# A change to a kernel

A Trainium2 kernel in raw Bass. Each change is traced through the code before it is run; then its result is given, and at the end why.

## The inputs

The reference program's inputs, by name, type and shape:

~~~text
x: float32 [16, 64, 256]
ctx_1024: float32 [16, 1601, 256]
mask_BxS2_bk0: bool [16, 1601]
L0_xattn_g1: float32 [256]
L0_xattn_b1: float32 [256]
L0_xattn_g2: float32 [256]
L0_xattn_b2: float32 [256]
L0_xattn_Wq: float32 [256, 1024]
L0_xattn_Wkv: float32 [256, 2048]
L0_xattn_Wout: float32 [1024, 256]
L0_attn_W_q: float32 [256, 256]
L0_attn_b_q: float32 [256]
L0_attn_W_k: float32 [256, 256]
L0_attn_b_k: float32 [256]
L0_attn_W_v: float32 [256, 256]
L0_attn_b_v: float32 [256]
L0_attn_W_o: float32 [256, 256]
L0_attn_b_o: float32 [256]
L0_ffn_w1: float32 [4, 256, 1024]
L0_ffn_b1: float32 [4, 1024]
L0_ffn_w2: float32 [4, 1024, 256]
L0_ffn_b2: float32 [4, 256]
L0_ffn_wr: float32 [256, 4]
L0_ffn_br: float32 [4]
~~~

## The kernel

This version passes the check below. Parts that the changes do not touch are left out, as marked.

~~~python
from contextlib import ExitStack
import numpy as np
import concourse.bass as bass
from concourse import mybir
ALU = mybir.AluOpType
ACT = mybir.ActivationFunctionType
AX = mybir.AxisListType
F32 = mybir.dt.float32
F32R = mybir.dt.float32r
BF16 = mybir.dt.bfloat16
U8 = mybir.dt.uint8
P = 128
B, L, D = 16, 64, 256
N = 1601
KD = D // P
# ... lines 16 to 18 left out
E4, HID = 4, 1024
HT = HID // P
ROWS = B * L
RT = ROWS // P
CH = 13
# ... lines 24 to 118 left out
class Batch:
    def __init__(self, off, turn=None):
        self.off, self.turn = off, turn
    def lin(self, k, c):
        n = self.off * k + c
        return n if self.turn is None else self.turn * k + n
    def use(self, e):
        if self.turn is None and self.off == 0:
            return USE0[e]
        return self.lin(NUSE, NUSE0 - NUSE + (USE_END if self.off == B else USE)[e])
    def bank(self, e):
        if self.turn is None and self.off == 0:
            return USE0[e] % 2
        return (NUSE0 + (USE_END if self.off == B else USE)[e]) % 2
    def least(self, k, c):
        return self.off * k + c
def wait(eng, sem, batch, k, c):
    assert batch.turn is None or batch.least(k, c) > 0
    if batch.least(k, c) > 0:
        eng.wait_ge(sem, batch.lin(k, c))
# ... lines 139 to 154 left out
def split_pair(pe, out, weights, moving, first, last):
    for n, (a, b) in enumerate(HL3):
        mm = pe.matmul(out, weights(a), moving(b), start=first and n == 0, stop=last and n == 2)
    return mm
class Link:
    def __init__(self, eng, sem, n, each, before):
        self.eng, self.sem, self.n, self.each, self.k = eng, sem, n, each, before
    def __call__(self, ins):
        self.k += 1
        ins.then_inc(self.sem, 1)
        self.eng.wait_ge(self.sem, self.n.lin(self.each, self.k))
class Context:
    def __init__(self, nc, ins, lat_scratch, q_scratch, W, ctx):
        def sb(name, shape, dt):
            return ctx.enter_context(nc.sbuf_tensor(name, shape, dt))
        def sem(name):
            return ctx.enter_context(nc.semaphore(name))
        self.W, self.rows, self.mask = W, ins["ctx"], ins["mask"]
        self.lat_scratch, self.q_scratch = lat_scratch, q_scratch
# ... lines 174 to 196 left out
    def load_rows(self, sp, n, index, g):
# ... lines 198 to 203 left out
        else:
            sp.dma_start(self.raw[L:P, 12, :], self.rows[index, TAIL:LAST, :]).then_inc(self.rows_in[3], 16)
            sp.dma_start(self.raw[0:L, 12, :], self.lat_scratch[index]).then_inc(self.rows_in[3], 16)
    def load_centre(self, sp, n, index):
        wait(sp, self.keys_done, n, 4, 0)
        wait(sp, self.k_full, n, 8, 0)
        sp.dma_start(self.raw[:, 13, :], self.rows[index, LAST, :].partition_broadcast(P)).then_inc(self.rows_in[4], 16)
# ... lines 211 to 214 left out
    def q_block_low(self, dve, n, queries):
        W = self.W
# ... lines 217 to 228 left out
    def q_block_high(self, act, n, queries):
        for h in range(2):
            s = slice(h * L, h * L + L)
            act.activation(self.W["qblk"][s, :, 0, s], queries[s, :, :], ACT.Copy).then_inc(self.qblk_high, 1)
    def mask_bias(self, pool, n):
        bias, mask8 = self.W["bias"], self.mask8
# ... lines 235 to 240 left out
    def deviations(self, pool, n, part):
# ... lines 242 to 244 left out
        link = Link(pool, self.pool_step, n, 18, 9 * part)
# ... lines 246 to 256 left out
        pool.tensor_tensor(self.shift[:, cols], self.rstd[:, cols], negmean, ALU.mult).then_inc(self.rstd_done, 1)
    def centre_key(self, eng, n):
        link = Link(eng, self.centre_step, n, 7, 0)
        wait(eng, self.norm_done, n, 14, 1)
        wait(eng, self.k_full, n, 8, 0)
        link(eng.tensor_tensor(self.xn0[:, :], self.raw[:, 13, :], self.W["g1"][:, :], ALU.mult))
        link(eng.tensor_tensor(self.xn0[:, :], self.xn0[:, :], self.W["b1"][:, :], ALU.add))
    def centre(self, eng, n, g):
        raw, g1 = self.raw, self.W["g1"]
        link = Link(eng, self.centre_step, n, 7, 2 + g)
        if g < 3:
            wait(eng, self.norm_done, n, 14, 4 * g + 5)
            rows = raw[:, 4 * g:4 * g + 4, :]
            link(eng.tensor_tensor(rows, rows, raw[:, 13:14, :].to_broadcast([P, 4, D]), ALU.subtract))
            eng.tensor_tensor(rows, rows, g1[:, :].unsqueeze(1).to_broadcast([P, 4, D]), ALU.mult
                              ).then_inc(self.keys_done, 1)
            return
        wait(eng, self.norm_done, n, 14, 14)
        wait(eng, self.keys_done, n, 4, 3)
        link(eng.tensor_tensor(raw[L:P, 12, :], raw[L:P, 12, :], raw[L:P, 13, :], ALU.subtract))
        link(eng.tensor_tensor(raw[L:P, 12, :], raw[L:P, 12, :], g1[L:P, :], ALU.mult))
        eng.tensor_tensor(raw[0:L, 12, :], raw[0:L, 12, :], self.xn0[0:L, :], ALU.subtract).then_inc(self.keys_done, 1)
        wait(eng, self.keys_done, n, 4, 4)
    def prepare(self, pool, n):
        self.deviations(pool, n, 0)
        self.centre_key(pool, n)
        self.centre(pool, n, 0)
# ... lines 284 to 294 stand in the diff
    wraw = sb("wraw", [P, 3, 2 * INNER], F32)
    wq = sb("wq", [P, KD, 2, INNER], F32R)
    qstage = sb("qstage", [P, B, PAIRS, L], F32)
    g2 = sb("g2", [P, D], F32)
    b2 = sb("b2", [P, D], F32)
    stats = sb("stats0", [P, RT, 6], F32)
    mv = sb("mv", [P, RT, 2], F32)
# ... lines 302 to 306 left out
    bank = [ctx.enter_context(nc.psum_tensor(f"bank0_{n}", [P, 512], F32)) for n in range(4)]
# ... lines 308 to 333 left out
    def _(sp):
        sp.dma_start(x[:, :, :], ins["x"].rearrange("(t p) d -> p t d", p=P)).then_inc(x_in, 16)
        sp.dma_start(g2[:, :], ins["g2"].partition_broadcast(P)).then_inc(g2_in, 16)
        sp.dma_start(b2[:, :], ins["b2x"].partition_broadcast(P)).then_inc(g2_in, 16)
# ... lines 338 to 342 left out
        sp.dma_start(W["g1"][:, :], ins["g1"].partition_broadcast(P)).then_inc(g1_in, 16)
        sp.dma_start(W["b1"][:, :], ins["b1x"].partition_broadcast(P)).then_inc(g1_in, 16)
        sp.dma_start(F.mask8[:, :], F.mask[0, :].partition_broadcast(P)).then_inc(F.mask_in, 16)
# ... lines 346 to 348 left out
        sp.dma_start(F.lat_scratch.rearrange("(t b) l d -> (b l) t d", b=2), lat[:, :, :]).then_inc(lat_out, 16)
# ... lines 350 to 359 left out
    def _(pool):
        chain = [0]
        def link(ins):
            chain[0] += 1
            ins.then_inc(pool0, 1)
            pool.wait_ge(pool0, chain[0])
# ... lines 366 to 377 left out
        pool.tensor_tensor(rboth[:, :], rstd1[:, :], rstd2[:, :], ALU.mult).then_inc(rboth_done, 1)
# ... lines 379 to 387 left out
    def _(dve):
# ... lines 389 to 395 left out
        for t in range(RT):
            dve.wait_ge(mv_done, t + 1)
            dve.scalar_tensor_tensor(out=lat[:, t, :], in0=x[:, t, :], scalar=mv[:, t, 0:1], in1=g2[:, :],
                                     op0=ALU.subtract, op1=ALU.mult).then_inc(scaled, 1)
        dve.wait_ge(rboth_done, 1)
        for t in range(RT):
            dve.wait_ge(scaled, t + 1)
            dve.scalar_tensor_tensor(out=lat[:, t, :], in0=lat[:, t, :], scalar=rboth[:, t:t + 1], in1=b2[:, :],
                                     op0=ALU.mult, op1=ALU.add).then_inc(lat_done, 1)
        for n in range(4):
            dve.wait_ge(high_done, n + 1)
            k, half = n % 2, n // 2
# ... lines 408 to 415 left out
        for g in range(4):
            F.centre(dve, first, g)
            if g in (0, 3):
# ... lines 419 to 421 left out
                dve.tensor_tensor(to[:, :, 1, :], src, to[:, :, 0, :].bitcast(F32), ALU.subtract).then_inc(wl_done, 1)
    @block.scalar
    def _(act):
        act.wait_ge(w_in[0], 16)
        act.activation(splits[0][1][:, :, 0, :], splits[0][0], ACT.Copy).then_inc(wh_done, 1)
        for n in range(4):
            act.wait_ge(bank_full, n + 1)
            k, half = n % 2, n // 2
            act.activation(latT[:, k, 0, half * 512:half * 512 + 512], bank[n][:, :], ACT.Copy).then_inc(high_done, 1)
        between = {5: (13, 0, 1), 6: (2, 3), 7: (4, 5), 8: (6, 7), 9: (8, 9), 10: (10, 11), 11: (12,)}
        for n in range(16):
            t, a = n // 4, 2 * (n % 4)
            act.wait_ge(bank_full, 5 + n)
            act.activation(qstage[:, 4 * t:4 * t + 4, a:a + 2, :].rearrange("p b a l -> p a b l"),
                           bank[n % 4][:, :].rearrange("p (a b l) -> p a b l", a=2, l=L),
                           ACT.Copy, scale=DX ** -0.5).then_inc(q_done, 1)
# ... lines 438 to 443 left out
            if n in (4, 15):
                m = 1 if n == 4 else 2
                act.wait_ge(w_in[m], 16)
                act.activation(splits[m][1][:, :, 0, :], splits[m][0], ACT.Copy).then_inc(wh_done, 1)
    @block.tensor
    def _(pe):
        pe.wait_ge(ident_done, 1)
        for n in range(4):
            k, half = n % 2, n // 2
            pe.wait_ge(lat_done, 4 * half + 4)
            for t in range(4):
                mm = pe.transpose(bank[n][:, t * P:(t + 1) * P], lat[:, 4 * half + t, k * P:(k + 1) * P], W["ident"][:, :])
            mm.then_inc(bank_full, 1)
        pe.wait_ge(wql_done, KD)
        for n in range(16):
# ... lines 459 to 464 left out
            for half in range(2):
                pair = 2 * (n % 4) + half
                for k in range(KD):
                    mm = split_pair(pe, bank[n % 4][:, half * 256:(half + 1) * 256],
                                    lambda q: wq[:, k, q, pair * P:(pair + 1) * P],
                                    lambda q: latT[:, k, q, t * 256:(t + 1) * 256], k == 0, k == KD - 1)
            mm.then_inc(bank_full, 1)
STAGED = (("wout", 0, PAIRS, D), ("wqk", PAIRS * D, KD, 2 * D), ("wvs", (PAIRS + 2 * KD) * D, KD, D))
def staged(stage, at, k, width):
    return stage[:, :, :].rearrange("p c d -> p (c d)")[:, at:at + k * width].rearrange("p (k n) -> p k n", k=k)
def block_1(nc, ins, F, y_scratch, shared, ctx):
    W = shared
    def sb(name, shape, dt):
        return ctx.enter_context(nc.sbuf_tensor(name, shape, dt))
    def ps(name):
        return ctx.enter_context(nc.psum_tensor(name, [P, 512], F32))
    def sem(name):
        return ctx.enter_context(nc.semaphore(name))
    raw, xn0, q_in, mask_in, val_done, score_out = F.raw, F.xn0, F.q_in, F.mask_in, F.val_done, F.score_out
    keys_done, mask_done, qblk_done, t_full, k_full = F.keys_done, F.mask_done, F.qblk_done, F.t_full, F.k_full
# ... lines 485 to 490 left out
    ystage, y_out = W["ystage"], W["y_out"]
# ... lines 492 to 503 left out
    k_high, k_done = sem("k_high"), sem("k_done1")
    x0_next = sem("x0_next")
    x0_done = sem("x0_done")
    val_high = sem("val_high")
    score_full = sem("score_full")
    max_done = sem("max_done")
    exp_done = sem("exp_done")
    rsum_done = sem("rsum_done")
    prob_done = sem("prob_done")
    pv_done = sem("pv_done")
    out_high = sem("out_high")
    out_done = sem("out_done")
    block = ctx.enter_context(nc.Block())
    @block.sync
    def _(sp):
        def load_q_mask(n, index):
            wait(sp, mask_done, n, 2, 0)
            wait(sp, qblk_done, n, 2, 0)
            sp.dma_start(q32[:, :, :], F.q_scratch[index]).then_inc(q_in, 16)
            sp.dma_start(F.mask8[:, :], F.mask[index, :].partition_broadcast(P)).then_inc(mask_in, 16)
        def store_y(b, h, e, index):
            sp.wait_ge(t_done, b.use(e) + 1)
            sp.dma_start(y_scratch[index, :, 4 * h:4 * h + 4, :], ystage[:, h, :, :]).then_inc(y_out[h], 16)
        def step(b, x, y):
            nxt = Batch(b.off + 1, b.turn)
            if b.off == B:
# ... lines 530 to 533 left out
            if ("B",) in y:
                F.load_centre(sp, nxt, nxt.lin(1, 0))
                wait(sp, val_done, nxt, 4, -3)
            if ("Y", 0) in x:
                store_y(b, 0, ("Y", 0), b.lin(1, -1))
# ... lines 539 to 555 left out
    def _(act):
        def half(b, events):
            for e in events:
                kind = e[0]
# ... lines 560 to 562 left out
                if kind == "Y":
                    wait(act, y_out[e[1]], b, 16, -16)
                    act.activation(ystage[0:L, e[1], :, :],
                                   bank[0:L, :].rearrange("p (a x) -> p a x", a=4)[:, :, 0:L], ACT.Copy).then_inc(t_high, 1)
                if kind == "T":
# ... lines 568 to 570 left out
                    act.activation(probT[:, slot, 0, :], bank[:, :], ACT.Copy).then_inc(t_high, 1)
                if kind == "Q":
                    wait(act, score_out, b, 32, 4 * e[1] - 4)
                    act.activation(qkT[:, e[1] % 2, :, 0, :], bank[:, 0:KD * P].rearrange("p (k x) -> p k x", k=KD),
                                   ACT.Copy).then_inc(t_high, 1)
                if kind == "K":
# ... lines 577 to 581 left out
                    if g == 3:
                        wait(act, x0_done, b, 1, 0)
                        act.activation(x0next[:, k:k + 1], bank[:, at + P:at + P + 1], ACT.Copy).then_inc(x0_next, 1)
                    act.activation(keyT[:, k, 0, a * P:z * P], bank[:, at:at + (z - a) * P], ACT.Copy).then_inc(k_high, 1)
# ... lines 586 to 590 left out
                if kind == "O":
# ... lines 592 to 594 left out
                    for k in range(KD):
                        act.activation(outT[:, k, 0, :], o_bank[k][:, :], ACT.Identity, bias=x0T[:, k:k + 1]).then_inc(out_high, 1)
                if kind == "N":
# ... lines 598 to 601 left out
                    act.activation(val[:, a:z, 0, :], raw[:, a:z, :], ACT.Copy).then_inc(val_high, 1)
# ... lines 603 to 610 left out
    def _(dve):
        def half(b, events):
            for e in events:
                kind = e[0]
# ... lines 615 to 617 left out
                if kind == "Y":
                    wait(dve, y_out[e[1]], b, 16, -16)
                    dve.tensor_copy(ystage[L:P, e[1], :, :],
                                    bank[L:P, :].rearrange("p (a x) -> p a x", a=4)[:, :, L:P]).then_inc(t_done, 1)
                if kind == "T":
                    slot, _ = value_bank(min(e[1], 1), e[2])
                    dve.tensor_tensor(probT[:, slot, 1, :], bank[:, :], probT[:, slot, 0, :].bitcast(F32),
                                      ALU.subtract).then_inc(t_done, 1)
                if kind == "Q":
                    dve.tensor_tensor(qkT[:, e[1] % 2, :, 1, :], bank[:, 0:KD * P].rearrange("p (k x) -> p k x", k=KD),
                                      qkT[:, e[1] % 2, :, 0, :].bitcast(F32), ALU.subtract).then_inc(t_done, 1)
                if kind == "K":
# ... lines 630 to 633 left out
                    dve.tensor_tensor(keyT[:, k, 1, a * P:z * P], bank[:, at:at + (z - a) * P],
                                      keyT[:, k, 0, a * P:z * P].bitcast(F32), ALU.subtract).then_inc(k_done, 1)
# ... lines 636 to 639 left out
                        dve.tensor_copy(maxes[:, :, 4:5], W["bias"][:, KEYS:KEYS + 1].unsqueeze(1).to_broadcast([P, PAIRS, 1]))
                    if j == 0:
                        dve.tensor_copy(prob[:, i, KEYS:KEYS + 1], W["bias"][:, KEYS:KEYS + 1])
                    wait(dve, score_full, b, 32, 4 * i + j + 1)
                    s = slice(j * QTR, (j + 1) * QTR)
                    apart(dve.tensor_tensor_reduce(out=prob[:, i, s], in0=s_bank[j][:, 0:QTR], in1=W["bias"][:, s],
                                                   scale=1.0, scalar=NEG, op0=ALU.add, op1=ALU.max,
                                                   accum_out=maxes[:, i, j:j + 1]), mask_done).then_inc(score_out, 1)
# ... lines 648 to 681 left out
    def _(pe):
        ident = W["ident"]
        def half(b, events):
            for e in events:
                kind = e[0]
# ... lines 687 to 762 left out
def constants(nc, ctx):
    return {"stage": ctx.enter_context(nc.sbuf_tensor("stage", [P, CH + 1, D], F32)),
            "ystage": ctx.enter_context(nc.sbuf_tensor("ystage", [P, 2, 4, L], F32)),
            "y_out": [ctx.enter_context(nc.semaphore(f"y_out{h}")) for h in range(2)],
            "self_in": [ctx.enter_context(nc.semaphore(f"self_in{n}")) for n in range(4)],
            "w1_in": ctx.enter_context(nc.semaphore("w1_in")),
            "ident": ctx.enter_context(nc.sbuf_tensor("ident", [P, P], F32)),
            "neghalf": ctx.enter_context(nc.sbuf_tensor("neghalf", [P, 16], F32))}
def shared(nc, ctx):
    def sb(name, shape, dt):
        return ctx.enter_context(nc.sbuf_tensor(name, shape, dt))
    return {
        "g1": sb("g1", [P, D], F32),
        "b1": sb("b1", [P, D], F32),
        "bias": sb("bias", [P, KEYS + 1], BF16),
# ... lines 778 to 781 left out
def block_2(nc, ins, y_scratch, x2, xn2T, W, ctx):
    def sb(name, shape, dt):
        return ctx.enter_context(nc.sbuf_tensor(name, shape, dt))
    def sem(name):
        return ctx.enter_context(nc.semaphore(name))
# ... lines 787 to 889 left out
        for to, name in ((bqk, "bqk"), (bv, "bv"), (bo, "bo")):
            sp.dma_start(to[:, :], ins[name].partition_broadcast(P)).then_inc(c_in, 16)
        sp.dma_start(rot[:, :, :], ins["rot"]).then_inc(c_in, 16)
        for to, name in ((causal, "causal"), (headmask, "headmask"), (vmask, "vmask")):
# ... lines 894 to 956 left out
        link = Chain(pool, own["pool"])
# ... lines 958 to 1002 left out
    def _(dve):
        link = Chain(dve, own["dve"])
        tmp, to = weights[0]
# ... lines 1006 to 1011 left out
        def low(to, src, high, done):
            dve.tensor_tensor(to, src, high.bitcast(F32), ALU.subtract).then_inc(S[done], 1)
        def run(name, t):
# ... lines 1015 to 1052 left out
            if name == "c2":
                dve.wait_ge(S["s_exp"], t + 1)
                link(dve.tensor_reduce(sm[:, z, :], sc[:, z, :, :], AX.X, ALU.add))
                dve.reciprocal(rsm[:, z, :], sm[:, z, :]).then_inc(S["sum_done"], 1)
            if name == "c3":
# ... lines 1058 to 1061 left out
                dve.tensor_tensor(att[:, z, :].rearrange("p (h i) -> p h i", h=H), bank[5][:, 0:D].rearrange("p (h i) -> p h i", h=H),
                                  rsm[:, z, :].unsqueeze(2).to_broadcast([P, H, DH]), ALU.mult).then_inc(S["att_done"], 1)
# ... lines 1064 to 1066 left out
            if name == "d2":
                dve.wait_ge(S["o_full"], t + 1)
                dve.wait_ge(S["x1b_done"], t + 1)
                dve.tensor_tensor(x2[:, t, :], bank[7][:, 0:D], x1[:, t, :], ALU.add).then_inc(S["x2_done"], 1)
# ... lines 1071 to 1085 left out
    def _(pe):
        ident = W["ident"]
        def run(name, t):
# ... lines 1089 to 1157 left out
            if name == "d1":
# ... lines 1159 to 1161 left out
                for k in range(KD):
                    mm = pe.transpose(bank[7][:, k * P:(k + 1) * P], att[:, z, k * P:(k + 1) * P], ident[:, :])
                mm.then_inc(S["attT_full"], 1)
            if name == "d2":
                pe.wait_ge(S["attT_low"], t + 1)
                pe.wait_ge(wl_done, 3)
                for k in range(KD):
                    mm = split_pair(pe, bank[7][:, 0:D], lambda q: attT[:, z, k, q, :], lambda q: wo[:, k, q, :],
                                    k == 0, k == KD - 1)
                mm.then_inc(S["o_full"], 1)
            if name == "d3":
                pe.wait_ge(S["xn2_done"], t + 1)
                for k in range(KD):
# ... lines 1175 to 1181 stand in the diff
        return ctx.enter_context(nc.semaphore(name))
    w1raw = staged(W["stage"], 0, KD, HID)
# ... lines 1184 to 1198 stand in the diff
    br = sb("br", [P, E4], F32)
    logit = sb("logit", [P, RT, E4], F32)
    rank = sb("rank", [P, RT, E4], F32)
# ... lines 1202 to 1263 stand in the diff
        sp.wait_ge(out_done3, 16 * RT)
    @block.scalar
    def _(act):
        def split_w1(e):
            wait(act, w1_in, e, 16, 16)
            wait(act, h_full, e, 16, 0)
# ... lines 1270 to 1300 stand in the diff
            wait(dve, w1_high, e, 1, 1)
# ... lines 1302 to 1378 stand in the diff
        def link(ins):
# ... lines 1380 to 1441 stand in the diff
            x2 = kept.enter_context(nc.sbuf_tensor("x2", [P, RT, D], F32))
            xn2T = kept.enter_context(nc.sbuf_tensor("xn2T", [P, KD, 2, ROWS], F32R))
# ... lines 1444 to 1450 stand in the diff
    def flat(name):
        return np.ascontiguousarray(inputs[name])
    def lay(a):
        return np.ascontiguousarray(a)
    order = np.array([h * 16 + i for h in range(16) for i in (*range(0, 16, 2), *range(1, 16, 2))])
    wkv = flat("L0_xattn_Wkv")
    mask = flat("mask_BxS2_bk0")
    mask = np.concatenate([mask[:, :TAIL].reshape(B, P, CPP).transpose(0, 2, 1).reshape(B, TAIL), mask[:, TAIL:]], 1)
    half = np.arange(8, dtype=np.float32)
    theta = np.float32(1.0) / np.float32(10000.0) ** (half / np.float32(8))
    angle = (np.arange(P) % L).astype(np.float32)[:, None] * theta[None, :]
    parts = np.arange(P)
    arrays = {
        "x": lay(flat("x").reshape(ROWS, D)), "ctx": flat("ctx_1024"), "mask": lay(mask),
# ... lines 1465 to 1470 left out
        "w1": flat("L0_ffn_w1"), "w2": flat("L0_ffn_w2"), "b1": lay(flat("L0_ffn_b1").reshape(E4, HT, P).transpose(0, 2, 1)),
        "b2e": lay(flat("L0_ffn_b2").reshape(-1)), "wr": flat("L0_ffn_wr"), "br": flat("L0_ffn_br"),
# ... lines 1473 to 1476 left out
    }
    nc = bacc.Bacc("TRN2", target_bir_lowering=False, num_devices=1)
    in_map, ins = {}, {}
    for name, a in arrays.items():
        in_map[f"in_{name}"] = a
        ins[name] = nc.dram_tensor(f"in_{name}", a.shape, mybir.dt.from_np(a.dtype), kind="ExternalInput").ap()
    out = nc.dram_tensor("out", (ROWS, D), F32, kind="ExternalOutput").ap()
# ... lines 1484 to 1489 stand in the diff
~~~

## The check

Each version is built for the chip and then run in the instruction-level simulator with its race detector on. The run must end, and the outputs must be finite and agree with the reference within bounds. A version can fail by a data race, a semaphore race, a deadlock, NaN or inf, wrong values, a read of memory that it has not written, or a refusal by the build. The simulator fills memory that was never written with NaN and refuses most reads of bytes that still belong to an earlier tile.

## Change 1, to the kernel above

~~~diff
--- before.py
+++ after.py
@@ -284,11 +284,12 @@
         self.deviations(pool, n, 1)
         for g in range(1, 4):
             self.centre(pool, n, g)
-def block_0(nc, ins, F, W, ctx):
+def block_0(nc, ins, F, W, used, ctx):
     def sb(name, shape, dt):
         return ctx.enter_context(nc.sbuf_tensor(name, shape, dt))
     def sem(name):
-        return ctx.enter_context(nc.semaphore(name))
+        used.append(nc.alloc_semaphore(name))
+        return used[-1]
     x = sb("x0_rows", [P, RT, D], F32)
     lat = sb("lat", [P, RT, D], F32)
     latT = sb("latT", [P, KD, 2, ROWS], F32R)
@@ -1175,7 +1176,9 @@
                     mm = pe.transpose(bank[7][:, k * P:(k + 1) * P], xn2[:, z, k * P:(k + 1) * P], ident[:, :])
                 mm.then_inc(S["xn2T_full"], 1)
         stages(run)
-def block_3(nc, ins, out, x2, xn2T, W, ctx):
+HRING = 8
+GATE_AT = (6, 7)
+def block_3(nc, ins, out, gate_scratch, x2, xn2T, W, ctx):
     def sb(name, shape, dt):
         return ctx.enter_context(nc.sbuf_tensor(name, shape, dt))
     def sem(name):
@@ -1184,15 +1187,19 @@
     w2raw = sb("w2raw", [P, HT, D], F32)
     w1 = sb("w1", [P, KD, 2, HID], F32R)
     w2 = sb("w2", [P, HT, 2, D], F32R)
-    b1 = sb("b1e", [P, HT], F32)
+    b1 = sb("b1e", [P, E4, HT], F32)
     b2 = sb("b2e", [P, E4, D], F32)
-    gb = sb("gb", [P, HT], F32)
-    gbs = sb("gbs", [P, 2, HT, P], F32R)
-    hid = sb("hid", [P, 2, 512], F32)
+    gb = sb("gb", [P, E4, HT], F32)
+    hid = sb("hid", [P, HRING, 512], F32)
     hT = sb("hT", [P, HT, 2, ROWS], F32R)
-    cexp = sb("cexp", [P, D], F32)
+    prod = sb("prod", [P, HT, D], F32)
+    cacc = sb("cacc", [P, D], F32)
     csum = sb("csum", [P, D], F32)
-    ydiff = sb("ydiff", [P, 2, D], F32)
+    ones = sb("ones", [P, P], F32)
+    diag = sb("diag", [P, RT, P], F32)
+    gate_all = sb("gate_all", [P, E4 - 1, ROWS], F32)
+    gate_rows = sb("gate_rows", [E4 * RT, P], F32)
+    ysum = sb("ysum", [P, 2, KD, 512], F32)
     wrraw = sb("wrraw", [P, KD, E4], F32)
     wr = sb("wr", [P, KD, 2, E4], F32R)
     rT = sb("rT", [E4, ROWS], F32)
@@ -1202,62 +1209,69 @@
     cmp = sb("cmp", [P, RT, E4], F32)
     top = sb("top", [P, RT, 1], F32)
     gate = sb("gate", [P, RT, E4], F32)
+    gate_e = sb("gate_e", [P, E4, RT], F32)
     gsum = sb("gsum", [P, RT, 1], F32)
-    gcur = sb("gcur", [P, RT], F32)
     hbank = [ctx.enter_context(nc.psum_tensor(f"hbank{n}", [P, 512], F32)) for n in range(2)]
-    ybank = [ctx.enter_context(nc.psum_tensor(f"ybank{n}", [P, 512], F32)) for n in range(3)]
-    rbank = [ctx.enter_context(nc.psum_tensor(f"rbank{n}", [P, 512], F32)) for n in range(3)]
+    ybank = [[ctx.enter_context(nc.psum_tensor(f"ybank{n}{k}", [P, 512], F32)) for k in range(KD)] for n in range(2)]
+    rbank = [ctx.enter_context(nc.psum_tensor(f"rbank{n}", [P, 512], F32)) for n in range(2)]
+    rT_bank, logit_bank, gate_bank = ybank[0], ybank[1][0], ybank[1][1]
     r_in = sem("r_in")
     b2_in = sem("b2_in")
     w1_in, w2_in, b1_in = W["w1_in"], sem("w2_in3"), sem("b1_in")
     wr_high, wr_done = sem("wr_high"), sem("wr_done")
     rT_full, rT_out = sem("rT_full"), sem("rT_out")
     r_full = sem("router_full")
+    logit_done = sem("logit_done")
     g_max, g_exp, g_done = sem("g_max"), sem("g_exp"), sem("g_done")
+    gateT_full, gateT_out = sem("gateT_full"), sem("gateT_out")
+    diag_done, gate0_full = sem("diag_done"), sem("gate0_full")
+    gate_in = [sem(f"gate_in{n}") for n in range(E4 - 1)]
     dve_step = sem("dve_step3")
-    b2_sum = sem("b2_sum")
     pool_step = sem("pool_step3")
+    sum_ready = sem("sum_ready")
     w1_high, w1_done = sem("w1_high"), sem("w1_done")
-    w2_high, w2_done = sem("w2_high3"), sem("w2_done3")
-    gb_done, gb_high, gb_low = sem("gb_done"), sem("gb_high"), sem("gb_low")
+    w2_high, w2_done, w2_used = sem("w2_high3"), sem("w2_done3"), sem("w2_used")
+    gb_done = sem("gb_done")
     h_full = sem("h_full")
     h_gelu = sem("h_gelu")
+    h_gated = sem("h_gated")
     h_high = sem("h_high")
     h_done = sem("h_done")
     y_full = sem("y_full")
-    y_got = sem("y_got")
-    y_add = sem("y_add")
-    c_add = sem("c_add")
-    g_cur = sem("g_cur")
+    y_out = sem("y_out3")
+    c_full, c_done, x2_plus = sem("c_full"), sem("c_done"), sem("x2_plus")
+    f_full = sem("f_full")
     fin_done = sem("fin_done")
     out_done3 = sem("out_done3")
-    def experts(eng, body):
-        body(Batch(0), True)
-        with eng.Fori(0, E4 - 2) as turn:
-            body(Batch(1, turn), True)
-        body(Batch(E4 - 1), False)
+    experts = [Batch(e) for e in range(E4)]
+    HALF = [slice(half * 512, half * 512 + 512) for half in range(2)]
     block = ctx.enter_context(nc.Block())
     @block.sync
     def _(sp):
         def load_w1(n):
             wait(sp, w1_done, n, 1, 0)
-            sp.dma_start(w1raw[:, :, :], ins["w1"][n.lin(1, 0)].rearrange("(k p) n -> p k n", p=P)).then_inc(w1_in, 16)
+            sp.dma_start(w1raw[:, :, :], ins["w1"][n.off].rearrange("(k p) n -> p k n", p=P)).then_inc(w1_in, 16)
         def load_w2(n):
             wait(sp, w2_done, n, 1, 0)
-            sp.dma_start(w2raw[:, :, :], ins["w2"][n.lin(1, 0)].rearrange("(k p) n -> p k n", p=P)).then_inc(w2_in, 16)
-            wait(sp, h_gelu, n, 16, 0)
-            wait(sp, gb_done, n, 1, 0)
-            sp.dma_start(b1[:, :], ins["b1"][n.lin(1, 0)]).then_inc(b1_in, 16)
+            wait(sp, w2_used, n, 1, 0)
+            sp.dma_start(w2raw[:, :, :], ins["w2"][n.off].rearrange("(k p) n -> p k n", p=P)).then_inc(w2_in, 16)
         sp.dma_start(wrraw[:, :, :], ins["wr"].rearrange("(k p) n -> p k n", p=P)).then_inc(r_in, 16)
         sp.dma_start(br[:, :], ins["br"].partition_broadcast(P)).then_inc(b2_in, 16)
-        load_w2(Batch(0))
+        sp.dma_start(b1[:, :, :], ins["b1"].rearrange("e p t -> p e t")).then_inc(b1_in, 16)
+        load_w2(experts[0])
         sp.dma_start(b2[:, :, :].rearrange("p e d -> p (e d)"), ins["b2e"].partition_broadcast(P)).then_inc(b2_in, 16)
-        def body(e, more):
-            if more:
-                n = Batch(e.off + 1, e.turn)
-                load_w1(n)
-                load_w2(n)
-        experts(sp, body)
+        load_w1(experts[1])
+        sp.wait_ge(gateT_out, 1)
+        sp.dma_start(gate_scratch, gate_rows[:, :]).then_inc(gate_in[0], 16)
+        sp.wait_ge(gate_in[0], 16)
+        for e in range(1, E4):
+            sp.dma_start(gate_all[:, e - 1, :],
+                         gate_scratch[RT * e:RT * e + RT, :].rearrange("t p -> (t p)").partition_broadcast(P)
+                         ).then_inc(gate_in[e - 1], 16)
+        load_w2(experts[1])
+        for e in range(2, E4):
+            load_w1(experts[e])
+            load_w2(experts[e])
         for t in range(RT):
             sp.wait_ge(fin_done, t + 1)
             sp.dma_start(out[t * P:(t + 1) * P, :], x2[:, t, :]).then_inc(out_done3, 16)
@@ -1270,31 +1284,40 @@
             act.activation(w1[:, :, 0, :], w1raw[:, :, :], ACT.Copy).then_inc(w1_high, 1)
         act.wait_ge(r_in, 16)
         act.activation(wr[:, :, 0, :], wrraw[:, :, :], ACT.Copy).then_inc(wr_high, 1)
-        split_w1(Batch(0))
+        split_w1(experts[0])
         for half in range(2):
             act.wait_ge(rT_full, half + 1)
-            act.activation(rT[:, half * 512:(half + 1) * 512], rbank[half][0:E4, :], ACT.Copy).then_inc(rT_out, 1)
-        def body(e, more):
-            wait(act, b1_in, e, 16, 16)
-            act.activation(gb[:, :], b1[:, :], ACT.Gelu).then_inc(gb_done, 1)
-            wait(act, y_full, e, 9, 0)
-            wait(act, gb_done, e, 1, 1)
-            act.activation(gbs[:, 0, :, :], gb[:, :].unsqueeze(2).to_broadcast([P, HT, P]), ACT.Copy).then_inc(gb_high, 1)
-            for m in range(2 * HT):
+            act.activation(rT[:, HALF[half]], rT_bank[half][0:E4, :], ACT.Copy).then_inc(rT_out, 1)
+        act.wait_ge(b1_in, 16)
+        act.activation(gb[:, :, :], b1[:, :, :], ACT.Gelu).then_inc(gb_done, 1)
+        for e in experts:
+            lag = HRING - 1 if e.off == 0 else 2
+            def gelu(m):
+                z, t = m % HRING, m % HT
+                wait(act, h_full, e, 16, m + 1)
+                wait(act, h_done, e, 16, m + 1 - HRING)
+                act.activation(hid[:, z, :], hbank[m % 2][:, :], ACT.Gelu, bias=b1[:, e.off, t:t + 1]).then_inc(h_gelu, 1)
+            def high(m):
                 half, t = divmod(m, HT)
-                z = m % 2
-                s = slice(half * 512, half * 512 + 512)
-                wait(act, h_full, e, 16, m + 1)
-                wait(act, h_done, e, 16, m - 1)
-                act.activation(hid[:, z, :], hbank[z][:, :], ACT.Gelu, bias=b1[:, t:t + 1]).then_inc(h_gelu, 1)
-                wait(act, h_gelu, e, 16, m + 1)
-                act.activation(hT[:, t, 0, s], hid[:, z, :], ACT.Copy).then_inc(h_high, 1)
-            if e.turn is None and e.off == 0:
-                act.wait_ge(g_max, 1)
-                act.activation(gate[:, :, :], gate[:, :, :], ACT.Exp).then_inc(g_exp, 1)
-            if more:
-                split_w1(Batch(e.off + 1, e.turn))
-        experts(act, body)
+                wait(act, h_gated, e, 16, m + 1)
+                act.activation(hT[:, t, 0, HALF[half]], hid[:, m % HRING, :], ACT.Copy).then_inc(h_high, 1)
+            for m in range(2 * HT + lag):
+                if m < 2 * HT:
+                    gelu(m)
+                if e.off == 0 and m == 2:
+                    act.wait_ge(g_max, 1)
+                    act.activation(gate[:, :, :], gate[:, :, :], ACT.Exp).then_inc(g_exp, 1)
+                if e.off == 0 and m == 6:
+                    act.wait_ge(gateT_full, 1)
+                    act.activation(gate_rows[:, :], gate_bank[0:E4 * RT, 0:P], ACT.Copy).then_inc(gateT_out, 1)
+                if m >= lag:
+                    high(m - lag)
+            if e.off < E4 - 1:
+                split_w1(experts[e.off + 1])
+        for half in range(2):
+            for k in range(KD):
+                act.wait_ge(y_full, 4 * E4 - 4 + 2 * half + k + 1)
+                act.activation(ysum[:, half, k, :], ybank[half][k][:, :], ACT.Copy).then_inc(y_out, 1)
     @block.vector
     def _(dve):
         def split_w1(e):
@@ -1302,77 +1325,73 @@
             dve.tensor_tensor(w1[:, :, 1, :], w1raw[:, :, :], w1[:, :, 0, :].bitcast(F32), ALU.subtract).then_inc(w1_done, 1)
         dve.wait_ge(wr_high, 1)
         dve.tensor_tensor(wr[:, :, 1, :], wrraw[:, :, :], wr[:, :, 0, :].bitcast(F32), ALU.subtract).then_inc(wr_done, 1)
-        split_w1(Batch(0))
+        split_w1(experts[0])
         dve.wait_ge(r_full, 1)
         dve.wait_ge(b2_in, 32)
-        dve.tensor_tensor(logit[:, :, :], rbank[2][:, 0:RT * E4].rearrange("p (t e) -> p t e", e=E4),
-                          br[:, :].unsqueeze(1).to_broadcast([P, RT, E4]), ALU.add).then_inc(dve_step, 1)
-        dve.wait_ge(dve_step, 1)
-        chain = [1]
+        dve.tensor_tensor(logit[:, :, :], logit_bank[:, 0:RT * E4].rearrange("p (t e) -> p t e", e=E4),
+                          br[:, :].unsqueeze(1).to_broadcast([P, RT, E4]), ALU.add).then_inc(logit_done, 1)
+        dve.wait_ge(logit_done, 1)
+        chain = [0]
         def link(ins):
             chain[0] += 1
             ins.then_inc(dve_step, 1)
             dve.wait_ge(dve_step, chain[0])
-        def rank_of(e):
+        link(dve.tensor_reduce(top[:, :, :], logit[:, :, :], AX.X, ALU.max))
+        dve.tensor_tensor(gate[:, :, :], logit[:, :, :], top[:, :, :].to_broadcast([P, RT, E4]), ALU.subtract
+                          ).then_inc(g_max, 1)
+        for e in range(E4):
             mine = logit[:, :, e:e + 1]
             link(dve.tensor_tensor(cmp[:, :, :], logit[:, :, :], mine.to_broadcast([P, RT, E4]), ALU.is_gt))
             if e:
                 link(dve.tensor_tensor(cmp[:, :, 0:e], logit[:, :, 0:e], mine.to_broadcast([P, RT, e]), ALU.is_ge))
             link(dve.tensor_reduce(rank[:, :, e:e + 1], cmp[:, :, :], AX.X, ALU.add))
-        def chosen():
-            link(dve.tensor_scalar(rank[:, :, :], rank[:, :, :], 2.0, None, ALU.is_lt))
-            link(dve.tensor_reduce(top[:, :, :], logit[:, :, :], AX.X, ALU.max))
-            dve.tensor_tensor(gate[:, :, :], logit[:, :, :], top[:, :, :].to_broadcast([P, RT, E4]), ALU.subtract
-                              ).then_inc(g_max, 1)
-        def gates():
-            dve.wait_ge(g_exp, 1)
-            link(dve.tensor_tensor(gate[:, :, :], gate[:, :, :], rank[:, :, :], ALU.mult))
-            link(dve.tensor_reduce(gsum[:, :, :], gate[:, :, :], AX.X, ALU.add))
-            link(dve.reciprocal(gsum[:, :, :], gsum[:, :, :]))
-            dve.tensor_tensor(gate[:, :, :], gate[:, :, :], gsum[:, :, :].to_broadcast([P, RT, E4]), ALU.mult
-                              ).then_inc(g_done, 1)
-        def body(e, more):
-            for m in range(2 * HT):
+        link(dve.tensor_scalar(rank[:, :, :], rank[:, :, :], 2.0, None, ALU.is_lt))
+        dve.wait_ge(g_exp, 1)
+        link(dve.tensor_tensor(gate[:, :, :], gate[:, :, :], rank[:, :, :], ALU.mult))
+        link(dve.tensor_reduce(gsum[:, :, :], gate[:, :, :], AX.X, ALU.add))
+        link(dve.reciprocal(gsum[:, :, :], gsum[:, :, :]))
+        dve.tensor_tensor(gate_e[:, :, :].rearrange("p e t -> p t e"), gate[:, :, :], gsum[:, :, :].to_broadcast([P, RT, E4]),
+                          ALU.mult).then_inc(g_done, 1)
+        dve.wait_ge(g_done, 1)
+        for t in range(RT):
+            dve.tensor_scalar(diag[:, t, :], W["ident"][:, :], gate_e[:, 0, t:t + 1], None, ALU.mult).then_inc(diag_done, 1)
+        dve.wait_ge(gb_done, 1)
+        for e in experts:
+            def gated(m):
                 half, t = divmod(m, HT)
-                s = slice(half * 512, half * 512 + 512)
+                if e.off == 0:
+                    dve.wait_ge(gate0_full, half + 1)
+                    g = rbank[half][:, :]
+                else:
+                    dve.wait_ge(gate_in[e.off - 1], 32 if e.off == 1 else 16)
+                    g = gate_all[:, e.off - 1, HALF[half]]
+                wait(dve, h_gelu, e, 16, m + 1)
+                dve.scalar_tensor_tensor(out=hid[:, m % HRING, :], in0=hid[:, m % HRING, :], scalar=gb[:, e.off, t:t + 1], in1=g,
+                                         op0=ALU.subtract, op1=ALU.mult).then_inc(h_gated, 1)
+            def low(m):
+                half, t = divmod(m, HT)
                 wait(dve, h_high, e, 16, m + 1)
-                dve.tensor_tensor(hT[:, t, 1, s], hid[:, m % 2, :], hT[:, t, 0, s].bitcast(F32), ALU.subtract).then_inc(h_done, 1)
+                dve.tensor_tensor(hT[:, t, 1, HALF[half]], hid[:, m % HRING, :], hT[:, t, 0, HALF[half]].bitcast(F32),
+                                  ALU.subtract).then_inc(h_done, 1)
+            for m in range(2 * HT + 2):
+                if m < 2 * HT:
+                    gated(m)
+                if m >= 2:
+                    low(m - 2)
                 if 4 <= m < 8:
                     if m == 4:
                         wait(dve, w2_in, e, 16, 16)
                     q = slice(2 * m - 8, 2 * m - 6)
                     dve.tensor_copy(w2[:, q, 0, :], w2raw[:, q, :]).then_inc(w2_high, 1)
-                if e.turn is None and e.off == 0:
-                    if m in (1, 3, 5, 7):
-                        rank_of(m // 2)
-                    if m == 12:
-                        chosen()
-            if more:
-                split_w1(Batch(e.off + 1, e.turn))
-            if e.turn is None and e.off == 0:
-                gates()
-            wait(dve, y_full, e, 9, 1)
-            dve.tensor_copy(cexp[:, :], ybank[0][:, 0:D]).then_inc(y_got, 1)
-            wait(dve, y_got, e, 9, 1)
-            dve.wait_ge(b2_sum, 1)
-            wait(dve, c_add, e, 1, 0)
-            dve.tensor_tensor(csum[:, :], csum[:, :], cexp[:, :], ALU.add).then_inc(c_add, 1)
-            dve.wait_ge(g_done, 1)
-            wait(dve, y_add, e, 8, 0)
-            dve.tensor_copy(gcur[:, :], gate[:, :, e.lin(1, 0)]).then_inc(g_cur, 1)
-            wait(dve, g_cur, e, 1, 1)
-            for t in range(RT):
-                wait(dve, y_full, e, 9, t + 2)
-                wait(dve, y_add, e, 8, t - 1)
-                dve.tensor_tensor(ydiff[:, t % 2, :], ybank[(t + 1) % 3][:, 0:D], cexp[:, :], ALU.subtract).then_inc(y_got, 1)
-                wait(dve, y_got, e, 9, t + 2)
-                dve.scalar_tensor_tensor(out=x2[:, t, :], in0=ydiff[:, t % 2, :], scalar=gcur[:, t:t + 1], in1=x2[:, t, :],
-                                         op0=ALU.mult, op1=ALU.add).then_inc(y_add, 1)
-                if not more:
-                    dve.wait_ge(c_add, E4)
-                    wait(dve, y_add, e, 8, t + 1)
-                    dve.tensor_tensor(x2[:, t, :], x2[:, t, :], csum[:, :], ALU.add).then_inc(fin_done, 1)
-        experts(dve, body)
+            if e.off < E4 - 1:
+                split_w1(experts[e.off + 1])
+        dve.wait_ge(sum_ready, 2)
+        dve.wait_ge(c_full, 1)
+        dve.tensor_tensor(csum[:, :], csum[:, :], rbank[0][:, 0:D], ALU.add).then_inc(c_done, 1)
+        dve.wait_ge(x2_plus, 1)
+        for t in range(RT):
+            dve.wait_ge(f_full, t + 1)
+            dve.tensor_tensor(x2[:, t, :], x2[:, t, :], rbank[(t + 1) % 2][:, 0:D], ALU.add).then_inc(fin_done, 1)
     @block.gpsimd
     def _(pool):
         chain = [0]
@@ -1380,62 +1399,108 @@
             chain[0] += 1
             ins.then_inc(pool_step, 1)
             pool.wait_ge(pool_step, chain[0])
+        pool.memset(ones[:, :], 1.0).then_inc(sum_ready, 1)
+        link(pool.memset(cacc[:, :], 0.0))
         pool.wait_ge(b2_in, 32)
         link(pool.tensor_tensor(b2[:, 0, :], b2[:, 0, :], b2[:, 1, :], ALU.add))
         link(pool.tensor_tensor(b2[:, 2, :], b2[:, 2, :], b2[:, 3, :], ALU.add))
-        pool.tensor_tensor(csum[:, :], b2[:, 0, :], b2[:, 2, :], ALU.add).then_inc(b2_sum, 1)
-        def body(e, more):
-            wait(pool, gb_high, e, 1, 1)
-            pool.tensor_tensor(gbs[:, 1, :, :], gb[:, :].unsqueeze(2).to_broadcast([P, HT, P]), gbs[:, 0, :, :].bitcast(F32),
-                               ALU.subtract).then_inc(gb_low, 1)
+        pool.tensor_tensor(csum[:, :], b2[:, 0, :], b2[:, 2, :], ALU.add).then_inc(sum_ready, 1)
+        pool.wait_ge(gb_done, 1)
+        for e in experts:
             wait(pool, w2_high, e, 4, 4)
             pool.tensor_tensor(w2[:, :, 1, :], w2raw[:, :, :], w2[:, :, 0, :].bitcast(F32), ALU.subtract
                                ).then_inc(w2_done, 1)
-        experts(pool, body)
+            pool.tensor_tensor(prod[:, :, :], w2raw[:, :, :], gb[:, e.off, :].unsqueeze(2).to_broadcast([P, HT, D]), ALU.mult
+                               ).then_inc(w2_used, 1)
+            pool.wait_ge(w2_used, e.off + 1)
+            link(pool.tensor_tensor(prod[:, 0:4, :], prod[:, 0:4, :], prod[:, 4:8, :], ALU.add))
+            link(pool.tensor_tensor(prod[:, 0:2, :], prod[:, 0:2, :], prod[:, 2:4, :], ALU.add))
+            link(pool.tensor_tensor(prod[:, 0, :], prod[:, 0, :], prod[:, 1, :], ALU.add))
+            link(pool.tensor_tensor(cacc[:, :], cacc[:, :], prod[:, 0, :], ALU.add))
+        pool.memset(prod[:, 0, :], 0.0).then_inc(sum_ready, 1)
+        pool.wait_ge(c_done, 1)
+        pool.tensor_tensor(x2[:, :, :], x2[:, :, :], csum[:, :].unsqueeze(1).to_broadcast([P, RT, D]), ALU.add
+                           ).then_inc(x2_plus, 1)
     @block.tensor
     def _(pe):
+        ident = W["ident"]
         pe.wait_ge(wr_done, 1)
         for side in range(2):
             for k in range(KD):
-                mm = split_pair(pe, rbank[side][0:E4, :], lambda q: wr[:, k, q, :],
-                                lambda q: xn2T[:, k, q, side * 512:(side + 1) * 512], k == 0, k == KD - 1)
+                mm = split_pair(pe, rT_bank[side][0:E4, :], lambda q: wr[:, k, q, :],
+                                lambda q: xn2T[:, k, q, HALF[side]], k == 0, k == KD - 1)
             mm.then_inc(rT_full, 1)
         for t in range(RT):
             pe.wait_ge(rT_out, 1 + t // 4)
-            mm = pe.transpose(rbank[2][:, t * E4:(t + 1) * E4], rT[:, t * P:(t + 1) * P], W["ident"][0:E4, 0:E4])
+            mm = pe.transpose(logit_bank[:, t * E4:(t + 1) * E4], rT[:, t * P:(t + 1) * P], ident[0:E4, 0:E4])
         mm.then_inc(r_full, 1)
-        def body(e, more):
+        def hidden(e, m):
+            half, t = divmod(m, HT)
+            wait(pe, h_gelu, e, 16, m - 1)
+            for k in range(KD):
+                mm = split_pair(pe, hbank[m % 2][:, :], lambda q: w1[:, k, q, t * P:(t + 1) * P],
+                                lambda q: xn2T[:, k, q, HALF[half]], k == 0, k == KD - 1)
+            mm.then_inc(h_full, 1)
+        def project(e, half, k):
+            for t in range(HT):
+                if k == 0:
+                    wait(pe, h_done, e, 16, 8 * half + t + 1)
+                mm = split_pair(pe, ybank[half][k][:, :], lambda q: w2[:, t, q, k * P:(k + 1) * P],
+                                lambda q: hT[:, t, q, HALF[half]], e.off == 0 and t == 0, e.off == E4 - 1 and t == HT - 1)
+            mm.then_inc(y_full, 1)
+        def give_back(t):
+            half = t // 4
+            pe.wait_ge(y_out, 2 * half + 2)
+            if t == 0:
+                pe.wait_ge(c_done, 1)
+            else:
+                pe.wait_ge(fin_done, t - 1)
+            for k in range(KD):
+                mm = pe.transpose(rbank[(t + 1) % 2][:, k * P:(k + 1) * P], ysum[:, half, k, (t % 4) * P:(t % 4 + 1) * P],
+                                  ident[:, :])
+            mm.then_inc(f_full, 1)
+        for e in experts:
             wait(pe, w1_done, e, 1, 1)
             for m in range(2 * HT):
-                half, t = divmod(m, HT)
-                s = slice(half * 512, half * 512 + 512)
-                wait(pe, h_gelu, e, 16, m - 1)
+                hidden(e, m)
+                if e.off == 0 and m == GATE_AT[0]:
+                    pe.wait_ge(g_done, 1)
+                    mm = pe.transpose(gate_bank[0:E4 * RT, 0:P], gate_e[:, :, :].rearrange("p e t -> p (e t)"), ident[:, :])
+                    mm.then_inc(gateT_full, 1)
+                if e.off == 0 and m == GATE_AT[1]:
+                    pe.wait_ge(sum_ready, 1)
+                    for half in range(2):
+                        pe.wait_ge(diag_done, 4 * half + 4)
+                        for t in range(4):
+                            mm = pe.matmul(rbank[half][:, t * P:(t + 1) * P], ones[:, :], diag[:, 4 * half + t, :],
+                                           start=True, stop=True)
+                        mm.then_inc(gate0_full, 1)
+            wait(pe, w2_done, e, 1, 1)
+            wait(pe, w2_high, e, 4, 4)
+            if e.off == 0:
+                pe.wait_ge(logit_done, 1)
+                pe.wait_ge(gateT_out, 1)
+            for half in range(2):
                 for k in range(KD):
-                    mm = split_pair(pe, hbank[m % 2][:, :], lambda q: w1[:, k, q, t * P:(t + 1) * P],
-                                    lambda q: xn2T[:, k, q, s], k == 0, k == KD - 1)
-                mm.then_inc(h_full, 1)
-            wait(pe, w2_done, e, 1, 1)
-            wait(pe, gb_low, e, 1, 1)
-            for r in range(RT + 1):
-                if r == 1:
-                    wait(pe, h_done, e, 16, 8)
-                if r == 5:
-                    wait(pe, h_done, e, 16, 16)
-                wait(pe, y_got, e, 9, r - 2)
-                for t in range(HT):
-                    mm = split_pair(pe, ybank[r % 3][:, 0:D],
-                                    (lambda q: gbs[:, q, t, :]) if r == 0 else (lambda q: hT[:, t, q, (r - 1) * P:r * P]),
-                                    lambda q: w2[:, t, q, :], t == 0, t == HT - 1)
-                mm.then_inc(y_full, 1)
-        experts(pe, body)
-def build(nc, ins, out, lat_scratch, q_scratch, y_scratch):
+                    project(e, half, k)
+                    if e.off == E4 - 1 and (half, k) == (0, 1):
+                        pe.wait_ge(sum_ready, 3)
+                        pe.matmul(rbank[0][:, 0:D], ones[:, :], cacc[:, :], start=True, stop=True).then_inc(c_full, 1)
+                    if e.off == E4 - 1 and (half, k) == (1, 0):
+                        for t in range(4):
+                            give_back(t)
+        for t in range(4, RT):
+            give_back(t)
+def build(nc, ins, out, lat_scratch, q_scratch, y_scratch, gate_scratch):
     with ExitStack() as ctx:
         W = constants(nc, ctx)
         with ExitStack() as cross:
             X = W | shared(nc, cross)
             F = Context(nc, ins, lat_scratch, q_scratch, X, cross)
+            used = []
             with ExitStack() as c:
-                block_0(nc, ins, F, X, c)
+                block_0(nc, ins, F, X, used, c)
+            nc.clear_and_free_semaphores(used)
             with ExitStack() as c:
                 block_1(nc, ins, F, y_scratch, X, c)
         with ExitStack() as kept:
@@ -1444,7 +1509,7 @@
             with ExitStack() as c:
                 block_2(nc, ins, y_scratch, x2, xn2T, W, c)
             with ExitStack() as c:
-                block_3(nc, ins, out, x2, xn2T, W, c)
+                block_3(nc, ins, out, gate_scratch, x2, xn2T, W, c)
 def kernel(**inputs):
     import concourse.bacc as bacc
     from concourse.bass_utils import run_bass_kernel_spmd
@@ -1484,6 +1549,7 @@
     lat_scratch = nc.dram_tensor("lat_scratch", (B, L, D), F32, kind="Internal").ap()
     q_scratch = nc.dram_tensor("q_scratch", (B, P, PAIRS, L), F32, kind="Internal").ap()
     y_scratch = nc.dram_tensor("y_scratch", (B, P, PAIRS, L), F32, kind="Internal").ap()
-    build(nc, ins, out, lat_scratch, q_scratch, y_scratch)
+    gate_scratch = nc.dram_tensor("gate_scratch", (E4 * RT, P), F32, kind="Internal").ap()
+    build(nc, ins, out, lat_scratch, q_scratch, y_scratch, gate_scratch)
     r = run_bass_kernel_spmd(nc, [in_map], core_ids=[0])
     return r.results[0]["out"].reshape(B, L, D)
~~~

### Trace

**Step 1, the diff in order.**
- `block_0`: local semaphores come from `nc.alloc_semaphore` into `used`; `build` calls `nc.clear_and_free_semaphores(used)` after the block's stack closes.
- `block_3` buffers: `b1`, `gb` hold all experts; `hid` has 8 slots; `prod`, `cacc`, `ones`, `diag`, `gate_all`, `gate_rows`, `ysum`, `gate_e` are new; `gbs`, `cexp`, `ydiff`, `gcur` go.
- PSUM: `hbank` 2, `ybank` 2x2, `rbank` 2; router results alias `ybank`.
- Semaphores: `h_gated`, `w2_used`, `gate_in`, `diag_done`, `gate0_full`, `sum_ready`, `y_out3`, `c_full`, `c_done`, `x2_plus`, `f_full` and others; `y_got`, `y_add`, `c_add`, `g_cur`, `gb_high`, `gb_low`, `b2_sum` go.
- SP: unrolled loads and a gate round trip through `gate_scratch`.
- ACT: gelu, delayed high copy, exp, gate rows, `ysum`.
- DVE: routing, `diag`, gating, low parts, final sum.
- Pool: constant term `cacc`, then x2 plus csum.
- PE: transposed projection accumulated over experts, gate broadcast, transposes back.

**Step 2, space.** Kept outside: stage 14336, ystage 2048, ident 512, neghalf 64, x2 8192, xn2T 16384, total 41536 bytes per partition. In block_3: w2raw 8192, w1 16384, w2 16384, b1 128, b2 4096, gb 128, hid 16384, hT 65536, prod 8192, cacc 1024, csum 1024, ones 512, diag 4096, gate_all 12288, gate_rows 512, ysum 8192, wrraw 32, wr 64, rT 4096, br 16, and 704 for logit, rank, cmp, top, gate, gate_e and gsum. That is 167984, and the whole is 209520. The Trainium skill's SBUF page leaves about 208 KiB after the descriptor scratch. The margin is about 3,300 bytes, so it fits. PSUM: 2+4+2 = 8 banks, exactly full.

**Step 3, the freed semaphores.** Can a block_0 semaphore be cleared while in use? `with ExitStack() as c` ends the Block before the call. The semaphores shared with block_1 belong to `Context` on `cross`, not to `used`. Whether the helper places a barrier around its clear is not printed. This remains a residual risk, not a finding.

**Step 4, early PSUM aliases.** `rT_bank = ybank[0]`; PE waits `rT_out` 1 and, at t=4, 2 before leaving the logit loop. `logit_bank` is `ybank[1][0]`, read by DVE; `gate_bank` is `ybank[1][1]`, read by ACT. The first `project` follows `pe.wait_ge(logit_done, 1)` and `pe.wait_ge(gateT_out, 1)`. All readers are done before the overwrite.

**Step 5, does expert 0 deadlock?** ACT: gelu(0..2), then `g_max`, which DVE gives after `r_full`; exp. PE hidden(6) needs h_gelu 5, available; then `g_done`, which needs only the exp. The transpose raises `gateT_full`; ACT, after gelu(6), proceeds. PE hidden(7) needs h_gelu 6, then `sum_ready` 1 and `diag_done` 4 and 8, which need nothing more of ACT once `g_done` is reached. ACT at m=7 runs gelu(7), then high(0), which needs h_gated 1: DVE gated(0) needs `gate0_full` 1, issued after hidden(7). DVE does gated(0), gated(1), gated(2), low(0); low(0) gets h_high 1. ACT gelu(8) wants h_done 1, satisfied by low(0). Gelu(15) wants h_done 8: low(7) comes after gated(9), whose gelu is already issued. The last trip, m=22, is high(15), and DVE m=17 is low(15). There is no cycle.

**Step 6, later experts.** With lag 2, ACT issues gelu(2) before high(0), and DVE issues gated(2) before low(0), so both advance. Ring reuse: for e=1, m=0, gelu waits 16+1-8 = 9, which is low(8) of e=0, the slot-0 user. Correct. Hidden(0) of e=1 waits h_gelu 15, i.e. gelu(14) on hbank 0. Correct.

**Step 7, is w2 or hT overwritten under the old projection?** DVE writes w2 at m=4 of e=1 with no `y_full` wait. But gated(4) waits h_gelu 21, gelu waited h_full 21, and PE issued that matmul after all of `project` for e=0; the Trainium skill's TensorE page says matmuls complete in program order. Pool's low part follows `w2_high` 8. ACT's first hT write follows h_gated 17, hence h_full 17. Ordered.

**Step 8, loads.** load_w2(1) waits w2_done 1 and w2_used 1; w2_done itself follows all four DVE copies, so every w2raw reader is covered. load_w1(1) waits w1_done 1. ACT's split for e=1 waits w1_in 32 and h_full 16. `load_w1(2)` waits w1_done 2, at the end of DVE's e=0. No wait on SP blocks a load required earlier: load_w2(1) is needed only at DVE m=4 of e=1.

**Step 9, the gate round trip.** `gate_e` flattened "(e t)" gives 32 columns, transposed to `gate_bank[0:32, 0:128]`; row 8e+t, column p. SP stores, waits `gate_in[0]` 16, then reads rows 8e..8e+7 as "(t p)", matching row index t*128+p of xn2T. The reload raises `gate_in[0]` to 32, and DVE uses 32 for e=1, 16 for the others. The DMA page's demand to wait for the first DMA's semaphore is met.

**Step 10, gate for expert 0.** ones.T @ diag gives gate[n] on every partition. Four `start=True` matmuls share a bank at disjoint columns; clearing bits keeps data, and none accumulates further. `gate_e` is waited via `g_done` before `diag`. Operands are legal: one PSUM input to the DVE instruction.

**Step 11, accumulation.** `start` only at e=0,t=0 over each full bank, `stop` at e=3,t=7. No other write enters ybank between. h_done is waited at k=0 for 8*half+t+1. Algebra: the gated (gelu − gelu(b1)) times w2, plus the ungated gelu(b1)·w2 and b2 terms, equals what the removed `ydiff` and `csum` lines formed.

**Step 12, cacc.** Pool zeroes cacc under `link`, multiplies into prod, waits w2_used e+1, and links each fold. The memset of prod raising `sum_ready` to 3 follows the last link, so cacc is complete. `sum_ready` 1, 2, 3 come from one engine, with links between 1 and 2, and 2 and 3. DVE waits 2 before csum, and 1 is the ones memset.

**Step 13, the tail.** c_full follows (0,1) of e=3. give_back(0) writes rbank[1] after y_out 2 and c_done. t=1 writes rbank[0], already read by DVE before c_done; its fin_done wait is 0. t=2 needs fin_done 1, the reader of rbank[1]; t=7 needs 6, the reader of t=5. DVE's fin needs x2_plus, which needs only c_done. ACT reads ybank at y_full 13 to 16, in bank order, while PE is in another bank. `ysum` for half 1 is waited by y_out 4. Pool's x2 write is ordered before DVE's.

**Step 14, weighing.** No printed line yields a fault. The riskiest access is DVE's w2 overwrite in the next expert, closed by `wait(dve, h_gelu, e, 16, m + 1)` in `gated` through h_full. What is left is the unprinted clear helper, a possible semaphore race, and the space margin of about 3,300 bytes. The forecast is a pass.

Verdict before the run: it passes the check (chance of passing: 80 in 100).

### Result

The version failed with a semaphore race.

~~~text
SemaphoreRace: Activation (I-1070) increments semaphore 129:k_high from 0 to 1 but is not ordered after Pool (I-611), which cleared it: on hardware the increment may land before that and be discarded.
~~~

## Trying a fix

Pool's I-611 clears semaphore 129; Activation's I-1070, the first increment of `k_high`, is not ordered after it. The change collects `block_0`'s semaphores in `used` and clears them with `nc.clear_and_free_semaphores(used)`. `block_1` then allocates `k_high`, likely on a number just freed. The end of `block_0`'s Block precedes the clear, so it cannot order what follows it, and nothing printed makes Activation wait for Pool before entering `block_1`. Step 3 left this only as a residual risk. The repair is to order every engine's later work after the clear, since any freed number may be reused by any engine or DMA. One all-engine barrier directly after the call does that. This is the only such call printed.

~~~diff
--- before.py
+++ after.py
@@ -1502,4 +1502,5 @@
                 block_0(nc, ins, F, X, used, c)
             nc.clear_and_free_semaphores(used)
+            nc.all_engine_barrier()
             with ExitStack() as c:
                 block_1(nc, ins, F, y_scratch, X, c)
~~~

Pool reaches the barrier after its clear, and no engine can enter `block_1` before Pool arrives, so `k_high` and every other reused semaphore is incremented only after I-611. The barrier adds no buffer, and all engines stand between two Blocks there, so it should not deadlock. What remains is whether the barrier orders the clear as the detector counts it, and whether a later fault in the new `block_3` was hidden by this early stop. Chance of passing: 85 in 100.

The patched version passed the check.

The pass confirms that a barrier after the clear removes the reported race and builds without a deadlock; `block_3` then passed too. The patched version was not run on a chip. It cures the fault by adding order for every engine, and gives up any overlap of Pool's clear with the start of `block_1`. Neither the body of `nc.clear_and_free_semaphores` nor what the barrier emits is printed: that Pool's I-611 comes from this call is inferred from the message, and the pass with a barrier directly after the call agrees with it. No other printed call needs the same repair.

## Why change 1 failed

The deciding rule is in the message: an increment must be ordered after the clear of that number, or the hardware may discard it. The Trainium skill's architecture overview supports the premise: engines run in parallel and synchronize only through semaphores. Before the change, `block_0` entered `nc.semaphore(name)` on its own stack, whose closing gave the semaphores back; what that exit emits is not printed, and that version passed. By the message, a chip could be harmed too: a lost increment would leave the new owner's count short, and its waiters could hang.

The trace in hindsight. Step 3 went wrong. It asked only "Can a block_0 semaphore be cleared while in use?" and answered from the closing of the Block and from `used` excluding the `Context` semaphores. That is the old owner's side. The word "free" in the call's name was not followed to the next owner, although `build` calls `block_1` directly afterwards and no wait on the clearing engine is printed between them. Step 3 did name the missing barrier, but filed it as "a residual risk, not a finding"; step 14 repeated it and forecast a pass.

The space sum of step 2 recounts to 209520 bytes, with about 3,300 spare.

To carry over. When a change clears and frees semaphores between blocks, follow each freed number to its next allocation and look for an order between the clear and the new owner's first increment on every engine. Checking only that the old users have finished is half the question.
